# A change to a kernel

A Trainium2 kernel in raw Bass. Each change is traced through the code before it is run; then its result is given, and at the end why.

## The inputs

From the reference program:

~~~python
kernel_name = 'mk_sandwich_d1_jaxref_r4_cb061b'
_drawn_inputs = setup_inputs
def setup_inputs(seed: int=0):
    np.random.seed(seed)
    _w = jnp.asarray
    def _L0_attn_setup():
        import jax, jax.numpy as jnp
        import numpy as np
        import math
        DIM = 256
        HEADS = 16
        HEAD_DIM = DIM // HEADS
        B, N = (1, 1024)
        key = jax.random.key(seed)
        k1, k2, k3, k4 = jax.random.split(key, 4)
        content = jax.random.normal(k1, (B, N, DIM), dtype=jnp.float32)
        Wq = jnp.eye(DIM, dtype=jnp.float32) + 0.02 * jax.random.normal(k2, (DIM, DIM), dtype=jnp.float32)
        Wk = jnp.eye(DIM, dtype=jnp.float32) + 0.02 * jax.random.normal(k3, (DIM, DIM), dtype=jnp.float32)
        Wv = jnp.eye(DIM, dtype=jnp.float32) + 0.02 * jax.random.normal(k4, (DIM, DIM), dtype=jnp.float32)
        return {'content': content, 'Wq': Wq, 'Wk': Wk, 'Wv': Wv}
    _L0_attn_in = _L0_attn_setup()
    def _L0_ffn_setup():
        import jax, jax.numpy as jnp
        import numpy as np
        B, S, D = (4, 512, 256)
        E, K = (8, 2)
        DFF = 4 * D
        key = jax.random.key(seed)
        k1, k2, k3, k4 = jax.random.split(key, 4)
        x = jax.random.normal(k1, (B, S, D), dtype=jnp.float32)
        router_w = jax.random.normal(k2, (D, E), dtype=jnp.float32) * (1.0 / np.sqrt(D))
        w_fc = jax.random.normal(k3, (E, D, DFF), dtype=jnp.float32) * (1.0 / np.sqrt(D))
        w_proj = jax.random.normal(k4, (E, DFF, D), dtype=jnp.float32) * (1.0 / np.sqrt(DFF))
        return {'x': x, 'router_w': router_w, 'w_fc': w_fc, 'w_proj': w_proj}
    _L0_ffn_in = _L0_ffn_setup()
    _d = {'L0_attn_content': _L0_attn_in['content'], 'L0_attn_Wq': _L0_attn_in['Wq'], 'L0_attn_Wk': _L0_attn_in['Wk'], 'L0_attn_Wv': _L0_attn_in['Wv'], 'L0_ffn_router_w': _L0_ffn_in['router_w'], 'L0_ffn_w_fc': _L0_ffn_in['w_fc'], 'L0_ffn_w_proj': _L0_ffn_in['w_proj']}
    _x0 = _d['L0_attn_content']
    _d['L0_attn_content'] = jax.random.normal(jax.random.fold_in(jax.random.key(seed), 1), (4, 1024, 256), dtype=_x0.dtype)
    del _x0
    return _d
def setup_inputs(seed=0):
    import zlib
    import numpy as np
    out = dict(_drawn_inputs(seed))
    spreads = {}
    factors = {}
    for name, (base, spread) in spreads.items():
        noise = np.random.default_rng([zlib.crc32(name.encode()), seed]).standard_normal(out[name].shape)
        drawn = base * np.exp(spread * noise) if base else spread * noise
        out[name] = jnp.asarray(drawn.astype(out[name].dtype))
    for name, factor in factors.items():
        out[name] = (out[name] * factor).astype(out[name].dtype)
    return out
~~~

## The kernel

This version passes the check below. Parts that the changes do not touch are left out, as marked.

~~~python
import concourse.bass as bass
from concourse import mybir
from contextlib import ExitStack
def sandwich(nc, x_d, wq_d, wk_d, wv_d, router_d, wfc_d, wproj_d, out_d):
    F32, BF16, I32, U32 = mybir.dt.float32, mybir.dt.bfloat16, mybir.dt.int32, mybir.dt.uint32
    ACT = mybir.ActivationFunctionType
    ALU = mybir.AluOpType
    AX = mybir.AxisListType
    ds = bass.ds
    P = 128
    NB, N, D = x_d.shape
    H, DH = 16, D // 16
    KC = D // P
    QT = N // P
    NH = NB * H
    TT = NB * QT
    E, _, FF = wfc_d.shape
    FC = FF // P
    TOPK = 2
    NT = TT * TOPK + E - 1
    REG = NB * N + P
    CT = 512
    TPC = CT // P
    CPB = N // CT
    TERMS = 6
    SROWS = TERMS * DH
    Q_SCALE = DH ** -0.5
    EPS = 1e-5
    WSTEP = KC * FF
    assert WSTEP == FC * D and CPB == 2 and N == 1024
    qk_d = nc.dram_tensor("qk_parts", [2, 3, NB * D, N], BF16, kind="Internal").ap()
    xs_d = nc.dram_tensor("expert_in", [E * REG, D], F32, kind="Internal").ap()
    ys_d = nc.dram_tensor("expert_out", [NT * P, D], F32, kind="Internal").ap()
# ... lines 34 to 36 left out
    with ctx:
        def sb(name, shape, dt=F32):
            return ctx.enter_context(nc.sbuf_tensor(name, shape, dt))
        def sem(name):
            return ctx.enter_context(nc.semaphore(name))
# ... lines 42 to 45 left out
        KB = 256
        GH = 4
        NSL = 3
        VW = DH + 1
        GQK = GH * 2 * KB
# ... lines 51 to 54 left out
        qs = [sl[:, 0:GQK].bitcast(BF16).rearrange("p (h n) -> p h n", h=GH) for sl in slots]
        ks = [sl[:, GQK:2 * GQK].bitcast(BF16).rearrange("p (h n) -> p h n", h=GH) for sl in slots]
        NET = 4
# ... lines 58 to 81 left out
        resid = [pb[:, o + s * CT:o + (s + 1) * CT] for s in range(2)]
        ident = sb("ident", [P, P])
        stats = sb("stats", [P, 2, TPC, 6])
        mv = sb("mv", [P, 2, TPC, 2])
        std = sb("std", [P, 2, TPC])
        rstd = sb("rstd", [P, 2, TPC])
        negmax = sb("negmax", [P, 2, QT])
        vone = sb("vone", [P, VW])
        rden = sb("rden", [P, QT, 4])
        mparts = sb("mparts", [P, 2, 3, QT], BF16)
        mres = sb("mres", [P, 2, QT])
        zero8 = sb("zero8", [P, QT])
        mT = sb("mT", [P, P], BF16)
        dmask = sb("dmask", [P, QT])
        identb = sb("identb", [P, P], BF16)
        warm = sb("warm", [P, 2])
        pause = sb("pause", [P, 1])
        causal = sb("causal", [P, P])
        cst0 = sb("cst0", [P, 1])
        router = sb("router", [P, KC, E])
        rt = sb("rt", [P, N])
        po_sb = rt[:, 0:N]
        TE = TPC * E
# ... lines 105 to 143 left out
        NG = 8
        ym = yx_f if NB == 4 else pa
        o = 0
        def piece(n):
            nonlocal o
            o += n
            return ym[:, o - n:o]
# ... lines 151 to 156 left out
        ps = ctx.enter_context(nc.psum_tensor("ps", [P, 8, 512], F32))
        def bk(i):
            return ps[:, i, :]
# ... lines 160 to 173 left out
        s_p2 = sem("s_p2")
        s_p3 = sem("s_p3")
        s_st = [sem(f"s_st{g}") for g in range(4)]
        s_v = sem("s_v")
        s_ve = sem("s_ve")
        s_wfc = sem("s_wfc")
        s_ld = [sem(f"s_ld{i}") for i in range(NSL)]
        s_S = sem("s_S")
        s_max = sem("s_max")
        s_sp = sem("s_sp")
        s_mtp = sem("s_mtp")
        s_mtc = sem("s_mtc")
        s_ex = sem("s_ex")
        s_vc = sem("s_vc")
        s_ST = sem("s_ST")
        s_expB = sem("s_expB")
        s_mask = sem("s_mask")
        s_pv = sem("s_pv")
        s_poz = sem("s_poz")
        s_poc = sem("s_poc")
        s_T4 = sem("s_T4")
        s_rc = sem("s_rc")
        s_norm = sem("s_norm")
# ... lines 197 to 240 left out
        s_o = sem("s_o")
        s_out = [sem(f"s_out{i}") for i in range(NG)]
        s_warm = sem("s_warm")
        block = ctx.enter_context(nc.Block())
        U = GH * QT
        NGR = NH // GH
        MROW = 96
        MR = 3 * QT
        assert SROWS == MROW and N == 1024 and NGR == 16 and QT == 8
        S_ORDER = (0, 7, 6, 1, 2, 5, 4, 3)
        BURSTS = tuple((i, hf) for hf in range(2) for i in range(QT))
        NBU = len(BURSTS)
        NCH = NBU * GH
        LAG_M, LAG_E, LAG_B, LAG_P = 9, 10, 7, 2
        NPC = 2
        def diagonal(b):
            i, hf = BURSTS[b]
            return hf == i // 4
        def upper(b):
            i, hf = BURSTS[b]
            return min(max((i + 1) * P - hf * 512, 0), 512)
        NDG = sum(diagonal(b) for b in range(NBU))
        at_chunk = [U + LAG_B + U * c // NCH for c in range(NCH)]
        at_mask = [at_chunk[GH * b + GH - 1] for b in range(NBU)]
        at_piece = [at_mask[n // NPC] + LAG_P + n % NPC for n in range(NPC * NBU)]
        ends = [max(b for b in range(NBU) if BURSTS[b][1] == hf) for hf in range(2)]
        at_poc = [at_piece[NPC * b + NPC - 1] + 1 for b in ends]
        at_turn = [x + 2 for x in at_poc]
        at_norm = [x + 2 for x in at_turn]
        def segments(b, piece):
            up = upper(b)
            if up == 0:
                return [("v", 256 * piece, 256 * piece + 256)]
            if not diagonal(b):
                return [("n", 256 * piece, 256 * piece + 256)]
            masked = ("d", up - P, up)
            return {128: [[("n", 0, 128), masked], [("v", 128, 512)]],
                    256: [[("n", 0, 256), masked], [("v", 256, 512)]],
                    384: [[("n", 0, 384)], [("v", 384, 512), masked]],
                    512: [[("n", 0, 256)], [("n", 256, 512), masked]]}[up][piece]
        at_m = [QT * hl + LAG_M for hl in range(GH)]
        at_parts = [QT * hl + QT for hl in range(GH)]
        at_ex = [QT * hl + LAG_E for hl in range(GH)]
        AT_VH = U - 2
        def due(at, k):
            return [(n, x // U) for n, x in enumerate(at) if x % U == k]
        events = [(c, back) for k in range(U) for c, back in due(at_chunk, k)]
        assert len(events) % 2 == 0 and NCH % 2 == 0
        at_event = {c: n for n, (c, back) in enumerate(events)}
        def ebank(c):
            return 4 + at_event[c] % 2
        def live(p, back):
            return not isinstance(p, int) or 0 <= p - back < NGR
        def free_bank(pe, p, c):
            m, pp = at_event[c] - 2, p
            while True:
                if m < 0:
                    m, pp = m + len(events), pp - 1
                    if isinstance(pp, int) and pp < 0:
                        return
                cc, back = events[m]
                if not live(pp, back):
                    m -= 2
                    continue
                pe.wait_ge(s_expB, NCH * (pp - back) + cc + 1)
                return
        PV0 = [at_piece[NPC * (b + 1 - QT)] for b in ends]
        for hl, x in enumerate(at_m):
            hf = hl in (1, 2)
            assert all((x - y) % U < (PV0[hf] - y) % U for y in (at_norm[hf] + 1,))
        assert [x // U for x in at_norm] == [1, 2] and [x // U for x in PV0] == [1, 1]
        M_BANK = (6, 7, 7, 6)
        M_BEFORE_PV = (GH + 1, GH + 3)
        CRT, CRP = 5, 3
        NCONST = 26
        def wait_pos(eng, s, v):
            if isinstance(v, int) and v <= 0:
                return
            eng.wait_ge(s, v)
        def groups(eng, body):
            for p in range(NSL):
                body(p, p)
            with eng.Fori(0, (NGR - 1 - NSL) // NSL) as r:
                for u in range(NSL):
                    body(NSL * r + (NSL + u), u)
            for p in range(NGR - 1, NGR + 2):
                body(p, p % NSL)
        def chunk_steps(eng, step):
            for cc in range(CPB):
                step(0, cc, NB > 1 or cc + 1 < CPB)
            if NB > 2:
                with eng.Fori(1, NB - 1) as b:
                    for cc in range(CPB):
                        step(b, cc, True)
            if NB > 1:
                for cc in range(CPB):
                    step(NB - 1, cc, cc + 1 < CPB)
        @block.sync
        def _(sp):
# ... lines 340 to 344 left out
            def store_parts(b, cc):
                c = CPB * b + cc
                for g in range(4):
                    sp.wait_ge(s_p3, 4 * c + g + 1)
                    ty, cg = divmod(g, KC)
                    sp.dma_start(qk_d[ty, :, ds(b * D + cg * P, P), cc * CT:(cc + 1) * CT]
                                 .rearrange("s r t -> r s t"), parts[g]).then_inc(s_st[g], 16)
            def load_next(b, cc):
                sp.wait_ge(s_xt, KC * (CPB * b + cc + 1))
                sp.dma_start(xc[cc], x_t[:, ds((CPB * (b + 1) + cc) * TPC, TPC), :]).then_inc(s_x[cc], 16)
# ... lines 355 to 359 left out
            Q_TERMS, K_TERMS = (0, 1, 2, 0, 1, 0), (0, 0, 0, 1, 1, 2)
            def load_group(g, u):
                for ty, (dst, terms) in enumerate(((qs[u], Q_TERMS), (ks[u], K_TERMS))):
                    for r, part in enumerate(terms):
                        sp.dma_start(dst[r * DH:(r + 1) * DH, :, :],
                                     qk_d[ty, part, ds(g * (GH * DH), GH * DH), :].rearrange("(h d) n -> d h n", d=DH))\
                          .then_inc(s_ld[u], 16)
            for cc in range(CPB):
                store_parts(NB - 1, cc)
# ... lines 369 to 381 left out
            def load_wfc(c):
                sp.dma_start(wfc_s[:, c:c + 1, :], wfc_v[:, c:c + 1, :]).then_inc(s_wfc, 16)
            with sp.Fori(0, (NGR - 1 - NSL) // NSL) as r:
                for u in range(NSL):
                    sp.wait_ge(s_ST, NCH * (NSL * r + (u + 1)))
                    load_group(NSL * r + (NSL + u), u)
            sp.wait_ge(s_ST, NCH * (NGR - NSL))
            load_group(NGR - 1, (NGR - 1) % NSL)
            sp.wait_ge(s_pv, NBU * NGR)
            for c in range(E * KC):
                load_wfc(c)
# ... lines 393 to 400 left out
            def fetch(t, s):
                at = sp.value_load(row[0:1, ds(t, 1)], min_val=0, max_val=E * REG - P)
                sp.dma_start(xslot[s], xs_d[ds(at, P), :]).then_inc(s_xs[s], 16)
# ... lines 404 to 408 left out
            def store_tile(t, s):
                sp.wait_ge(s_yo, t + 1)
                sp.dma_start(ys_d[ds(t * P, P), :], yslot[s]).then_inc(s_ys[s], 16)
            def load_tile(t, s):
                sp.wait_ge(s_mt, t - 1)
                fetch(t, s)
            load_tile(2, 0)
            NL = (NT - 3) // 2
# ... lines 417 to 431 left out
        def _(pool):
# ... lines 433 to 474 left out
            def split(b, cc):
                for g in range(4):
                    n = 4 * (CPB * b + cc) + g
                    pool.wait_ge(s_p2, n + 1)
                    pool.tensor_tensor(parts[g][:, 2, :], resid[g % 2], parts[g][:, 1, :],
                                       ALU.subtract).then_inc(s_p3, 1)
# ... lines 481 to 484 left out
            def body(p, u):
                for k in range(U):
                    for hl, back in due(at_parts, k):
                        if not live(p, back):
                            continue
                        h, s = GH * (p - back) + hl, hl % 2
                        nm, parts_ = negmax[:, s, :], mparts[:, s]
                        pool.wait_ge(s_max, QT * h + QT)
                        wait_pos(pool, s_mtp, h - 1)
                        pool.tensor_tensor(parts_[:, 0, :], nm, zero8[:, :], ALU.add).then_inc(s_sp, 1)
                        pool.wait_ge(s_sp, 4 * h + 1)
                        pool.tensor_tensor(mres[:, s, :], nm, parts_[:, 0, :], ALU.subtract).then_inc(s_sp, 1)
                        pool.wait_ge(s_sp, 4 * h + 2)
                        pool.tensor_tensor(parts_[:, 1, :], mres[:, s, :], zero8[:, :], ALU.add).then_inc(s_sp, 1)
                        pool.wait_ge(s_sp, 4 * h + 3)
                        pool.tensor_tensor(parts_[:, 2, :], mres[:, s, :], parts_[:, 1, :],
                                           ALU.subtract).then_inc(s_sp, 1)
                    for hl, back in due(at_ex, k):
                        if not live(p, back):
                            continue
                        h = GH * (p - back) + hl
                        pool.wait_ge(s_mtc, h + 1)
                        pool.tensor_tensor(qs[(u - back) % NSL][MROW:MROW + MR, hl, :]
                                           .rearrange("p (i q) -> p i q", i=QT),
                                           mT[MROW:MROW + MR, :].unsqueeze(1).to_broadcast([MR, QT, P]),
                                           dmask[MROW:MROW + MR, :].unsqueeze(2).to_broadcast([MR, QT, P]),
                                           ALU.mult).then_inc(s_ex, 1)
                        pool.wait_ge(s_ex, h + 1)
                    if k == AT_VH and live(p, 0):
                        wait_pos(pool, s_pv, NBU * (p - 2))
                        pool.tensor_copy(vh[u][:, :, :, 0:DH].rearrange("p h i d -> p (h i) d"),
                                         v_sb[:, ds(p * (GH * QT * DH), GH * QT * DH)]
                                         .rearrange("p (i d) -> p i d", d=DH)).then_inc(s_vc, 1)
                        pool.wait_ge(s_vc, p + 1)
                    for b, back in due(at_mask, k):
                        if not live(p, back) or not diagonal(b):
                            continue
                        g = p - back
                        pool.wait_ge(s_expB, NCH * g + GH * (b + 1))
                        wait_pos(pool, s_pv, NBU * g + b - NET + 1)
                        q = upper(b) - P
                        pool.tensor_tensor(md_sb[b % NET], et_sb[b % NET][:, :, q:q + P], causal[:, :].unsqueeze(1).to_broadcast([P, GH, P]),
                                           ALU.mult).then_inc(s_mask, 1)
                        pool.wait_ge(s_mask, NDG * g + sum(diagonal(x) for x in range(b + 1)))
            groups(pool, body)
            pool.wait_ge(s_xin, 16)
            pool.wait_ge(s_norm, 2 * NGR)
            pool.memset(zero, 0.0).then_inc(s_zero, 1)
            def add_x1(g):
                pool.wait_ge(s_y2, g + 1)
                pool.tensor_tensor(x1[:, g * TPC:(g + 1) * TPC, :], x1[:, g * TPC:(g + 1) * TPC, :],
                                   yx[:, g * TPC:(g + 1) * TPC, :], ALU.add).then_inc(s_add, 1)
            def scatter(g):
                pool.wait_ge(s_x2, g + 1)
                pool.wait_ge(s_pos, g + 1)
                for t in range(g * TPC, (g + 1) * TPC):
                    for j in range(TOPK):
                        pool.indirect_dma_start(out=xs_d, in_=yx[:, t, :], in_offset=None,
                                                out_offset=bass.IndirectOffsetOnAxis(ap=pos_in[:, j, t:t + 1], axis=0))\
                            .then_inc(s_sc, 16)
            G = TT // TPC
# ... lines 546 to 562 left out
        def _(act):
            act.wait_ge(s_zero, 1)
            nc.scalar.activation(warm[:, 0:1], cst0[:, 0:1], ACT.Sqrt).then_inc(s_warm, 1)
            def root_c(n, s):
                act.wait_ge(s_var, n + 1)
                nc.scalar.activation(std[:, s, :], mv[:, s, :, 1], ACT.Sqrt).then_inc(s_std, 1)
            def copy_xn(n, s):
                act.wait_ge(s_xt, KC * n + 1)
                wait_pos(act, s_v, 2 * (n - 1))
                nc.scalar.copy(xnT[s][:, 0, :], bk(0)).then_inc(s_xta, 1)
            def project(b, cc, nxt):
                c = CPB * b + cc
                for g in range(4):
# ... lines 576 to 578 left out
                    wait_pos(act, s_st[g], 16 * c)
                    nc.scalar.mul(parts[g][:, 0, :], bk(2 + g), Q_SCALE if g < KC else 1.0).then_inc(s_p1, 1)
                if nxt:
                    copy_xn(c + 1, 1 - cc)
# ... lines 583 to 593 left out
            act.wait_ge(s_warm, 1)
            nc.scalar.activation(warm[:, 1:2], cst0[:, 0:1], ACT.Exp).then_inc(s_warm, 1)
            def body(p, u):
                for k in range(U):
                    for hl, back in due(at_m, k):
                        if not live(p, back):
                            continue
                        h = GH * (p - back) + hl
                        act.wait_ge(s_mtp, h + 1)
                        wait_pos(act, s_ex, h)
                        nc.scalar.copy(mT[MROW:MROW + MR, :],
                                       bk(M_BANK[hl])[MROW:MROW + MR, 0:P]).then_inc(s_mtc, 1)
                    for c, back in due(at_chunk, k):
                        if not live(p, back):
                            continue
                        g, (b, hl) = p - back, divmod(c, GH)
                        act.wait_ge(s_ST, NCH * g + c + 1)
                        wait_pos(act, s_pv, NBU * g + b - NET + 1)
                        nc.scalar.activation(et_sb[b % NET][:, hl, :], bk(ebank(c)), ACT.Exp).then_inc(s_expB, 1)
            groups(act, body)
            act.wait_ge(s_warm, 2)
            nc.scalar.activation(warm[:, 0:1], cst0[:, 0:1], ACT.Sqrt).then_inc(s_warm, 1)
            def root_y(g):
                act.wait_ge(s_vary, g + 1)
                nc.scalar.activation(std[:, 0, :], mv[:, 0, :, 1], ACT.Sqrt).then_inc(s_stdy, 1)
            def root_x(g):
                act.wait_ge(s_varx, g + 1)
                nc.scalar.activation(std[:, 1, :], mv[:, 1, :, 1], ACT.Sqrt).then_inc(s_stdx, 1)
            def copy_x2(g):
                for kc in range(KC):
                    act.wait_ge(s_x2t, KC * g + kc + 1)
                    nc.scalar.copy(x2T[:, kc, :], bk(kc)).then_inc(s_x2e, 1)
            G = TT // TPC
# ... lines 627 to 638 left out
            act.wait_ge(s_d2, TT // TPC)
            nc.scalar.activation(gtmp[:, :], gtmp[:, :], ACT.Exp).then_inc(s_ex2, 1)
            nc.scalar.activation(warm[:, 1:2], cst0[:, 0:1], ACT.Gelu).then_inc(s_warm, 1)
            def mix(t):
                for hf in range(2):
                    act.wait_ge(s_fc, 2 * t + hf + 1)
                    wait_pos(act, s_ht, 2 * t)
                    nc.scalar.activation(hid[:, hf * 512:(hf + 1) * 512], bk(1 + hf), ACT.Gelu).then_inc(s_ge, 1)
                act.wait_ge(s_ht, 2 * t + 1)
                wait_pos(act, s_pr, t)
                nc.scalar.copy(hidT[:, 0:4, :], bk(3).rearrange("p (c t) -> p c t", c=4)).then_inc(s_hea, 1)
# ... lines 650 to 660 left out
        def _(pe):
            pe.wait_ge(s_ident, 1)
            pe.wait_ge(s_w, 64)
            def turn(n, s):
                pe.wait_ge(s_xn, n + 1)
                for kc in range(KC):
                    wait_pos(pe, (s_xta, s_xtd)[kc], n)
                    for t in range(TPC):
                        ins = nc.tensor.transpose(bk(kc)[:, t * P:(t + 1) * P], xc[s][:, t, kc * P:(kc + 1) * P],
                                                  ident[:, :])
                    ins.then_inc(s_xt, 1)
# ... lines 672 to 687 left out
                        for kc in range(KC):
                            ins = nc.tensor.matmul(bk(6 + j)[:, t * D:(t + 1) * D],
                                                   xnT[cc][:, kc, (2 * j + t) * P:(2 * j + t + 1) * P],
                                                   wqkv[:, 2, kc, :], start=(kc == 0), stop=(kc == KC - 1))
                    ins.then_inc(s_v, 1)
            turn(0, 0)
            chunk_steps(pe, project)
            pe.wait_ge(s_res, 4 * NB * CPB)
            pe.wait_ge(s_ve, 2 * NB * CPB)
            def body(p, u):
                for k in range(U):
                    for b, back in due(at_turn, k):
                        if not live(p, back):
                            continue
                        pe.wait_ge(s_poc, 2 * (p - back) + b + 1)
                        for t in range(4):
                            ins = nc.tensor.transpose(bk(6 + b)[:, t * P:(t + 1) * P],
                                                      po_sb[:, (4 * b + t) * P:(4 * b + t + 1) * P], ident[:, :])
                        ins.then_inc(s_T4, 1)
                    if live(p, 0):
                        hl, i = k // QT, S_ORDER[k % QT]
                        if k == 0:
                            pe.wait_ge(s_ld[u], 16 * 2 * TERMS * ((p - u) // NSL + 1) if isinstance(p, int) else
                                       (16 * 2 * TERMS // NSL) * (p + (NSL - u)))
                        wait_pos(pe, s_max, U * p + k - 1)
                        for hf in range(2):
                            ins = nc.tensor.matmul(bk(2 * (k % 2) + hf), qs[u][0:SROWS, hl, i * P:(i + 1) * P],
                                                   ks[u][0:SROWS, hl, hf * 512:(hf + 1) * 512], start=True, stop=True)
                        ins.then_inc(s_S, 1)
                    for hl, back in due(at_m, k):
                        if not live(p, back):
                            continue
                        h = GH * (p - back) + hl
                        pe.wait_ge(s_sp, 4 * h + 4)
                        wait_pos(pe, s_norm, 2 * (p - 2) + M_BANK[hl] - 5 if not isinstance(p, int) or p >= 2 else 0)
                        nc.tensor.matmul(bk(M_BANK[hl])[MROW:MROW + MR, 0:P],
                                         mparts[:, hl % 2].rearrange("p s i -> p (s i)"), identb[:, :],
                                         start=True, stop=True).then_inc(s_mtp, 1)
                    for n, (c, back) in enumerate(due(at_chunk, k)):
                        if n == 1:
                            pieces(p, u, k)
                        if not live(p, back):
                            continue
                        g, (b, hl) = p - back, divmod(c, GH)
                        v, (i, hf) = (u - back) % NSL, BURSTS[b]
                        if b == 0:
                            pe.wait_ge(s_ex, GH * g + hl + 1)
                        free_bank(pe, p, c)
                        nc.tensor.matmul(bk(ebank(c)),
                                         ks[v][0:MROW + MR, hl, i * P:(i + 1) * P],
                                         qs[v][0:MROW + MR, hl, hf * 512:(hf + 1) * 512],
                                         start=True, stop=True).then_inc(s_ST, 1)
            def pieces(p, u, k):
                for n, back in due(at_piece, k):
                    if not live(p, back):
                        continue
                    b, piece = divmod(n, NPC)
                    g, v, (i, hf) = p - back, (u - back) % NSL, BURSTS[b]
                    et, out = et_sb[b % NET], bk(6 + hf)
                    if b == 0 and piece == 0:
                        pe.wait_ge(s_vc, g + 1)
                    if i == 0 and piece == 0:
                        wait_pos(pe, s_norm, 2 * (g - 1) + hf + 1)
                        pe.wait_ge(s_mtc, min(GH * g + M_BEFORE_PV[hf], NH) if isinstance(g, int) else
                                   GH * g + M_BEFORE_PV[hf])
                    if piece == 0:
                        pe.wait_ge(s_expB, NCH * g + GH * (b + 1))
                    for n, (kind, q0, q1) in enumerate(segments(b, piece)):
                        if kind == "d":
                            pe.wait_ge(s_mask, NDG * g + sum(diagonal(x) for x in range(b + 1)))
                        for hl in range(GH):
                            rows, lhs, rhs = {
                                "v": (VW, vh[v][:, hl, i, :], et[:, hl, q0:q1]),
                                "n": (VW, vone[:, :], et[:, hl, q0:q1]),
                                "d": (DH, vh[v][:, hl, i, 0:DH], md_sb[b % NET][:, hl, :])}[kind]
                            ins = nc.tensor.matmul(out[32 * hl:32 * hl + rows, q0:q1], lhs, rhs,
                                                   start=(i == 0 and piece == 0 and n == 0), stop=False, skip_group_check=True)
                    if piece == NPC - 1:
                        ins.then_inc(s_pv, 1)
            pe.wait_ge(s_poz, 1)
            pe.wait_ge(s_const, NCONST)
            groups(pe, body)
            pe.wait_ge(s_expB, NCH * NGR)
            pe.wait_ge(s_max, QT * NH)
            pe.wait_ge(s_norm, 2 * NGR)
            def route(g):
                pe.wait_ge(s_x2, g + 1)
                for kc in range(KC):
                    wait_pos(pe, s_x2e, KC * g + kc - 1)
# ... lines 777 to 788 left out
            def count(g):
                pe.wait_ge(s_oh, g + 1)
                wait_pos(pe, s_rp, CRP * (g - 1) + 1 if g else 0)
                nc.tensor.matmul(rank[:, g * TPC:(g + 1) * TPC, :], lower[:, :], oh_bf[:, g * TPC:(g + 1) * TPC, :],
                                 start=(g == 0), stop=False, skip_group_check=True)
                for t in range(g * TPC, (g + 1) * TPC):
                    ins = nc.tensor.matmul(rank[:, t + 1:TT + 1, :], ones[:, :],
                                           oh_bf[:, t, :].unsqueeze(1).to_broadcast([P, TT - t, E]),
                                           start=False, stop=(t == TT - 1), skip_group_check=True)
                ins.then_inc(s_rank, 1)
            G = TT // TPC
# ... lines 800 to 806 left out
            def transpose_x(t, s):
                pe.wait_ge(s_xs[s], 16 * (t // 2 + 1) if isinstance(t, int) else t * 8 + 8 * (2 - s))
                wait_pos(pe, s_me, t)
                for kc in range(KC):
                    ins = nc.tensor.transpose(bk(0)[:, kc * P:(kc + 1) * P], xslot[s][:, kc * P:(kc + 1) * P],
                                              ident[:, :])
                ins.then_inc(s_mt, 1)
            def first_product(t, off):
                pe.wait_ge(s_me, t + 1)
                for hf in range(2):
                    wait_pos(pe, s_ge, 2 * t + hf - 1)
                    for kc in range(KC):
                        ins = nc.tensor.matmul(bk(1 + hf), xsT[:, kc, :],
                                               wfc[:, ds(off + (kc * FF + hf * 512), 512)],
                                               start=(kc == 0), stop=(kc == KC - 1))
                    ins.then_inc(s_fc, 1)
            def transpose_h(t):
                for hf in range(2):
                    pe.wait_ge(s_ge, 2 * t + hf + 1)
                    wait_pos(pe, (s_hea, s_hed)[hf], t)
                    for c in range(4):
                        ins = nc.tensor.transpose(bk(3 + hf)[:, c * P:(c + 1) * P],
                                                  hid[:, (4 * hf + c) * P:(4 * hf + c + 1) * P], ident[:, :])
                    ins.then_inc(s_ht, 1)
            def second_product(t, s, off):
                wait_pos(pe, s_yo, t - 1)
                pe.wait_ge(s_hea, t + 1)
                for c in range(FC):
                    if c == FC // 2:
                        pe.wait_ge(s_hed, t + 1)
                    ins = nc.tensor.matmul(bk(5 + s)[:, 0:D], hidT[:, c, :], arena[:, ds(off + c * D, D)],
                                           start=(c == 0), stop=(c == FC - 1))
                ins.then_inc(s_pr, 1)
            def expert(t):
                return pe.value_load(tab[0:1, ds(t, 1)], min_val=0, max_val=(E - 1) * WSTEP)
            def step(t, s, first=False, last=False):
                if not first:
                    transpose_h(t - 1)
                if not last:
                    first_product(t, expert(t))
                    if not (isinstance(t, int) and t == NT - 1):
                        transpose_x(t + 1, 1 - s)
                if not first:
                    second_product(t - 1, 1 - s, expert(t - 1))
# ... lines 851 to 863 left out
        def _(dve):
            def ln_stats(src, s, n, s_chain, chain0, s_out_):
                for t in range(n):
                    nc.vector.bn_stats(stats[:, s, t, :], src[t]).then_inc(s_chain, 1)
                dve.wait_ge(s_chain, chain0 + n)
                nc.vector.memset(pause[:, :], 0.0)
                for t in range(n):
                    nc.vector.bn_aggr(mv[:, s, t, :], stats[:, s, t, :]).then_inc(s_chain, 1)
                dve.wait_ge(s_chain, chain0 + 2 * n)
                nc.vector.tensor_scalar(mv[:, s, 0:n, 1], mv[:, s, 0:n, 1], EPS, None, ALU.add).then_inc(s_out_, 1)
            def ln_apply(dst, src, s, n, s_chain, chain1):
                nc.vector.reciprocal(rstd[:, s, 0:n], std[:, s, 0:n]).then_inc(s_chain, 1)
                dve.wait_ge(s_chain, chain1)
                for t in range(n):
                    ins = nc.vector.tensor_scalar(dst[t], src[t], mv[:, s, t, 0:1], rstd[:, s, t:t + 1],
                                                  ALU.subtract, ALU.mult)
                return ins
            CH = 2 * TPC + 1
            def stats_c(n, s, have):
                dve.wait_ge(s_x[s], have)
                ln_stats([xc[s][:, t, :] for t in range(TPC)], s, TPC, s_bn, CH * n, s_var)
            def apply_c(n, s):
                rows = [xc[s][:, t, :] for t in range(TPC)]
                dve.wait_ge(s_std, n + 1)
                ln_apply(rows, rows, s, TPC, s_bn, CH * (n + 1)).then_inc(s_xn, 1)
            def copy_xn(n, s):
                dve.wait_ge(s_xt, KC * (n + 1))
                wait_pos(dve, s_v, 2 * (n - 1))
                nc.vector.tensor_copy(xnT[s][:, 1, :], bk(1)).then_inc(s_xtd, 1)
# ... lines 893 to 915 left out
            def body(p, u):
                for k in range(U):
                    if live(p, 0):
                        hl, i = k // QT, S_ORDER[k % QT]
                        dve.wait_ge(s_S, U * p + k + 1)
                        if k % QT == 0:
                            wait_pos(dve, s_sp, 4 * (GH * p + hl - 1))
                        nc.vector.tensor_reduce(negmax[:, hl % 2, i:i + 1], ps[:, 2 * (k % 2):2 * (k % 2) + 2, :],
                                                AX.XY, ALU.max, negate=True).then_inc(s_max, 1)
                    for b, back in due(at_poc, k):
                        if not live(p, back):
                            continue
                        g = p - back
                        dve.wait_ge(s_pv, NBU * g + ends[b] + 1)
                        wait_pos(dve, s_T4, 2 * (g - 1) + b + 1)
                        nc.vector.tensor_copy(po_sb[:, b * 512:(b + 1) * 512], bk(6 + b)).then_inc(s_poc, 1)
                    for b, back in due(at_norm, k):
                        if not live(p, back):
                            continue
                        g = p - back
                        o4 = bk(6 + b).rearrange("p (i h r) -> p i h r", i=4, h=GH)
                        sl = slice(4 * b, 4 * b + 4)
                        dve.wait_ge(s_T4, 2 * g + b + 1)
                        nc.vector.reciprocal(rden[:, sl, :], o4[:, :, :, DH]).then_inc(s_rc, 1)
                        dve.wait_ge(s_rc, 2 * g + b + 1)
                        hh, bb = (GH * g) % H, (GH * g) // H
                        dst = yx[:, ds(bb * QT + 4 * b, 4), ds(hh * DH, GH * DH)]
                        nc.vector.tensor_tensor(dst.rearrange("p i (h d) -> p i h d", h=GH), o4[:, :, :, 0:DH],
                                                rden[:, sl, :].unsqueeze(3).to_broadcast([P, 4, GH, DH]),
                                                ALU.mult).then_inc(s_norm, 1)
            groups(dve, body)
            dve.wait_ge(s_norm, 2 * NGR)
            dve.wait_ge(s_xin, 16)
            G = TT // TPC
            def rows(buf, g):
                return [buf[:, ds(g * TPC + t, 1), :] for t in range(TPC)]
            def stats_y(g):
                ln_stats(rows(yx, g), 0, TPC, s_bny, CH * g, s_vary)
            def apply_y(g):
                dve.wait_ge(s_stdy, g + 1)
                ln_apply(rows(yx, g), rows(yx, g), 0, TPC, s_bny, CH * (g + 1)).then_inc(s_y2, 1)
            def stats_x(g):
                dve.wait_ge(s_add, g + 1)
                ln_stats(rows(x1, g), 1, TPC, s_bnx, CH * g, s_varx)
            def apply_x(g):
                dve.wait_ge(s_stdx, g + 1)
                ln_apply(rows(yx, g), rows(x1, g), 1, TPC, s_bnx, CH * (g + 1)).then_inc(s_x2, 1)
            rank = bk(3)[:, 0:(TT + 1) * E].rearrange("p (t e) -> p t e", e=E)
            def choose(g):
# ... lines 965 to 987 left out
                nc.vector.tensor_tensor(oh_bf[:, tiles, :], oh[:, 0, tiles, :], oh[:, 1, tiles, :],
                                        ALU.add).then_inc(s_oh, 1)
            def place(g):
                tiles, n = ds(g * TPC, TPC), CRP * g
                dve.wait_ge(s_rank, g + 1)
                nc.vector.tensor_tensor(slot_e, rank[:, tiles, :], region[:, :].unsqueeze(1).to_broadcast([P, TPC, E]),
                                        ALU.add).then_inc(s_rp, 1)
                dve.wait_ge(s_rp, n + 1)
                for j in range(TOPK):
# ... lines 997 to 1004 left out
            def group(g, third, fourth):
                stats_y(g)
                stats_x(g - 1)
                apply_y(g)
                apply_x(g - 1)
                if third:
                    choose(g - 2)
                if fourth:
                    place(g - 3)
# ... lines 1014 to 1029 left out
            def link(ins):
                n_r[0] += 1
                ins.then_inc(s_r, 1)
                dve.wait_ge(s_r, n_r[0])
# ... lines 1034 to 1075 left out
            def copy_x(t):
                dve.wait_ge(s_mt, t + 1)
                wait_pos(dve, s_fc, 2 * t)
                nc.vector.tensor_copy(xsT[:, :, :], bk(0)[:, 0:KC * P].rearrange("p (k t) -> p k t", k=KC))\
                  .then_inc(s_me, 1)
            def copy_h(t):
                dve.wait_ge(s_ht, 2 * t + 2)
                wait_pos(dve, s_pr, t)
                nc.vector.tensor_copy(hidT[:, 4:8, :], bk(4).rearrange("p (c t) -> p c t", c=4)).then_inc(s_hed, 1)
            def copy_y(t, s):
                dve.wait_ge(s_pr, t + 1)
                if not isinstance(t, int) or t >= 2:
                    dve.wait_ge(s_ys[s], 16 * (t // 2) if isinstance(t, int) else 8 * t - 8 * s)
                nc.vector.tensor_copy(yslot[s], bk(5 + s)[:, 0:D]).then_inc(s_yo, 1)
            def mix(t, s):
                if not isinstance(t, int) or t >= 1:
                    copy_h(t - 1)
                if not isinstance(t, int) or t < NT - 1:
                    copy_x(t + 1)
                if not isinstance(t, int) or t >= 1:
                    copy_y(t - 1, 1 - s)
# ... lines 1097 to 1147 left out
_INS = ['L0_attn_content', 'L0_attn_Wq', 'L0_attn_Wk', 'L0_attn_Wv', 'L0_ffn_router_w', 'L0_ffn_w_fc', 'L0_ffn_w_proj']
def kernel(**inputs):
# ... lines 1150 to 1155 left out
    for name in _INS:
        a = _np.ascontiguousarray(inputs[name])
        arrays[f"in_{name}"] = a
        args.append(nc.dram_tensor(f"in_{name}", a.shape, _mybir.dt.from_np(a.dtype), kind="ExternalInput").ap())
    shape = inputs[_INS[0]].shape
    args.append(nc.dram_tensor("out_0", shape, _mybir.dt.float32, kind="ExternalOutput").ap())
# ... lines 1162 to 1165 left out
~~~

## The check

Each version is built for the chip and then run in the instruction-level simulator with its race detector on. The run must end, and the outputs must be finite and agree with the reference within bounds. A version can fail by a data race, a semaphore race, a deadlock, NaN or inf, wrong values, a read of memory that it has not written, or a refusal by the build. The simulator fills memory that was never written with NaN and refuses most reads of bytes that still belong to an earlier tile. The race detector takes semaphore waits and drains, with what follows from them, as order. Queue order serves between TensorE's matmuls and transposes, except in the row-tile case below; on another engine it does not order a compute instruction's write after an earlier compute instruction's read, whatever the distance. It also counts as data races, when nothing orders them, two engines on one PSUM bank and 32-partition quadrant, reads included; two matmuls from different row tiles of one tiling mode into one bank and quadrant; and two Pool instructions in which different Q7 cores both read or both write the same 16 partitions, the cores being counted from each operand's start partition. A wait on an engine's compute instruction covers its earlier compute instructions. Most reads of SBUF or PSUM bytes last written under another tensor's name are refused, padding included.

## Change 1, to the kernel above

~~~diff
--- before.py
+++ after.py
@@ -88,6 +88,8 @@
         negmax = sb("negmax", [P, 2, QT])
         vone = sb("vone", [P, VW])
         rden = sb("rden", [P, QT, 4])
+        den_u = sb("den_u", [P, NSL, GH, QT // 2])
+        den_t = sb("den_t", [P, QT // 2, 4])
         mparts = sb("mparts", [P, 2, 3, QT], BF16)
         mres = sb("mres", [P, 2, QT])
         zero8 = sb("zero8", [P, QT])
@@ -180,6 +182,8 @@
         s_ld = [sem(f"s_ld{i}") for i in range(NSL)]
         s_S = sem("s_S")
         s_max = sem("s_max")
+        s_up = sem("s_up")
+        s_dt = sem("s_dt")
         s_sp = sem("s_sp")
         s_mtp = sem("s_mtp")
         s_mtc = sem("s_mtc")
@@ -247,11 +251,12 @@
         MROW = 96
         MR = 3 * QT
         assert SROWS == MROW and N == 1024 and NGR == 16 and QT == 8
-        S_ORDER = (0, 7, 6, 1, 2, 5, 4, 3)
-        BURSTS = tuple((i, hf) for hf in range(2) for i in range(QT))
+        HQ = QT // 2
+        S_ORDER = (0, 7, 1, 6, 2, 5, 3, 4)
+        BURSTS = tuple((i, 0) for i in range(HQ)) + tuple((i, 1) for i in range(QT))
         NBU = len(BURSTS)
         NCH = NBU * GH
-        LAG_M, LAG_E, LAG_B, LAG_P = 9, 10, 7, 2
+        LAG_M, LAG_E, LAG_B = 9, 10, 6
         NPC = 2
         def diagonal(b):
             i, hf = BURSTS[b]
@@ -260,9 +265,12 @@
             i, hf = BURSTS[b]
             return min(max((i + 1) * P - hf * 512, 0), 512)
         NDG = sum(diagonal(b) for b in range(NBU))
-        at_chunk = [U + LAG_B + U * c // NCH for c in range(NCH)]
+        CHUNKS_IN_4 = (0, 0, 1, 2, 2, 3)
+        PIECES_IN_4 = (4, 5, 7)
+        at_chunk = [U + LAG_B + 4 * (c // 6) + CHUNKS_IN_4[c % 6] for c in range(NCH)]
         at_mask = [at_chunk[GH * b + GH - 1] for b in range(NBU)]
-        at_piece = [at_mask[n // NPC] + LAG_P + n % NPC for n in range(NPC * NBU)]
+        at_piece = [U + LAG_B + 4 * (n // 3) + PIECES_IN_4[n % 3] for n in range(NPC * NBU)]
+        assert all(at_piece[NPC * b] >= at_mask[b] + 2 for b in range(NBU))
         ends = [max(b for b in range(NBU) if BURSTS[b][1] == hf) for hf in range(2)]
         at_poc = [at_piece[NPC * b + NPC - 1] + 1 for b in ends]
         at_turn = [x + 2 for x in at_poc]
@@ -304,13 +312,15 @@
                     continue
                 pe.wait_ge(s_expB, NCH * (pp - back) + cc + 1)
                 return
-        PV0 = [at_piece[NPC * (b + 1 - QT)] for b in ends]
+        begins = [min(b for b in range(NBU) if BURSTS[b][1] == hf) for hf in range(2)]
+        pv0 = [at_piece[NPC * b] for b in begins]
+        M_BANK = (6, 7, 6, 6)
+        M_BEFORE_PV = (GH + 1, GH + 2)
+        M_AFTER_NORM = (2, 2, 1, 2)
         for hl, x in enumerate(at_m):
-            hf = hl in (1, 2)
-            assert all((x - y) % U < (PV0[hf] - y) % U for y in (at_norm[hf] + 1,))
-        assert [x // U for x in at_norm] == [1, 2] and [x // U for x in PV0] == [1, 1]
-        M_BANK = (6, 7, 7, 6)
-        M_BEFORE_PV = (GH + 1, GH + 3)
+            hf = M_BANK[hl] - 6
+            assert 0 < (x - at_norm[hf]) % U < (pv0[hf] - at_norm[hf]) % U
+            assert M_AFTER_NORM[hl] == (at_norm[hf] + (x - at_norm[hf]) % U) // U
         CRT, CRP = 5, 3
         NCONST = 26
         def wait_pos(eng, s, v):
@@ -610,6 +620,14 @@
                         act.wait_ge(s_ST, NCH * g + c + 1)
                         wait_pos(act, s_pv, NBU * g + b - NET + 1)
                         nc.scalar.activation(et_sb[b % NET][:, hl, :], bk(ebank(c)), ACT.Exp).then_inc(s_expB, 1)
+                    if live(p, 0) and k % 2 == 1:
+                        hl, i = k // QT, S_ORDER[(k - 1) % QT]
+                        assert i < HQ
+                        act.wait_ge(s_max, U * p + k)
+                        if k == 1:
+                            wait_pos(act, s_dt, p - 2)
+                        nc.scalar.activation(bk(1), bk(1), ACT.Exp, bias=negmax[:, hl % 2, i:i + 1],
+                                             accum_out=den_u[:, u, hl, i:i + 1]).then_inc(s_up, 1)
             groups(act, body)
             act.wait_ge(s_warm, 2)
             nc.scalar.activation(warm[:, 0:1], cst0[:, 0:1], ACT.Sqrt).then_inc(s_warm, 1)
@@ -694,49 +712,18 @@
             chunk_steps(pe, project)
             pe.wait_ge(s_res, 4 * NB * CPB)
             pe.wait_ge(s_ve, 2 * NB * CPB)
-            def body(p, u):
-                for k in range(U):
-                    for b, back in due(at_turn, k):
-                        if not live(p, back):
-                            continue
-                        pe.wait_ge(s_poc, 2 * (p - back) + b + 1)
-                        for t in range(4):
-                            ins = nc.tensor.transpose(bk(6 + b)[:, t * P:(t + 1) * P],
-                                                      po_sb[:, (4 * b + t) * P:(4 * b + t + 1) * P], ident[:, :])
-                        ins.then_inc(s_T4, 1)
-                    if live(p, 0):
-                        hl, i = k // QT, S_ORDER[k % QT]
-                        if k == 0:
-                            pe.wait_ge(s_ld[u], 16 * 2 * TERMS * ((p - u) // NSL + 1) if isinstance(p, int) else
-                                       (16 * 2 * TERMS // NSL) * (p + (NSL - u)))
-                        wait_pos(pe, s_max, U * p + k - 1)
-                        for hf in range(2):
-                            ins = nc.tensor.matmul(bk(2 * (k % 2) + hf), qs[u][0:SROWS, hl, i * P:(i + 1) * P],
-                                                   ks[u][0:SROWS, hl, hf * 512:(hf + 1) * 512], start=True, stop=True)
-                        ins.then_inc(s_S, 1)
-                    for hl, back in due(at_m, k):
-                        if not live(p, back):
-                            continue
-                        h = GH * (p - back) + hl
-                        pe.wait_ge(s_sp, 4 * h + 4)
-                        wait_pos(pe, s_norm, 2 * (p - 2) + M_BANK[hl] - 5 if not isinstance(p, int) or p >= 2 else 0)
-                        nc.tensor.matmul(bk(M_BANK[hl])[MROW:MROW + MR, 0:P],
-                                         mparts[:, hl % 2].rearrange("p s i -> p (s i)"), identb[:, :],
-                                         start=True, stop=True).then_inc(s_mtp, 1)
-                    for n, (c, back) in enumerate(due(at_chunk, k)):
-                        if n == 1:
-                            pieces(p, u, k)
-                        if not live(p, back):
-                            continue
-                        g, (b, hl) = p - back, divmod(c, GH)
-                        v, (i, hf) = (u - back) % NSL, BURSTS[b]
-                        if b == 0:
-                            pe.wait_ge(s_ex, GH * g + hl + 1)
-                        free_bank(pe, p, c)
-                        nc.tensor.matmul(bk(ebank(c)),
-                                         ks[v][0:MROW + MR, hl, i * P:(i + 1) * P],
-                                         qs[v][0:MROW + MR, hl, hf * 512:(hf + 1) * 512],
-                                         start=True, stop=True).then_inc(s_ST, 1)
+            def chunk(p, u, c, back):
+                if not live(p, back):
+                    return
+                g, (b, hl) = p - back, divmod(c, GH)
+                v, (i, hf) = (u - back) % NSL, BURSTS[b]
+                if b == 0:
+                    pe.wait_ge(s_ex, GH * g + hl + 1)
+                free_bank(pe, p, c)
+                nc.tensor.matmul(bk(ebank(c)),
+                                 ks[v][0:MROW + MR, hl, i * P:(i + 1) * P],
+                                 qs[v][0:MROW + MR, hl, hf * 512:(hf + 1) * 512],
+                                 start=True, stop=True).then_inc(s_ST, 1)
             def pieces(p, u, k):
                 for n, back in due(at_piece, k):
                     if not live(p, back):
@@ -764,6 +751,43 @@
                                                    start=(i == 0 and piece == 0 and n == 0), stop=False, skip_group_check=True)
                     if piece == NPC - 1:
                         ins.then_inc(s_pv, 1)
+            def body(p, u):
+                for k in range(U):
+                    for b, back in due(at_turn, k):
+                        if not live(p, back):
+                            continue
+                        pe.wait_ge(s_poc, 2 * (p - back) + b + 1)
+                        for t in range(4):
+                            ins = nc.tensor.transpose(bk(6 + b)[:, t * P:(t + 1) * P],
+                                                      po_sb[:, (4 * b + t) * P:(4 * b + t + 1) * P], ident[:, :])
+                        ins.then_inc(s_T4, 1)
+                    if live(p, 0):
+                        hl, i = k // QT, S_ORDER[k % QT]
+                        if k == 0:
+                            pe.wait_ge(s_ld[u], 16 * 2 * TERMS * ((p - u) // NSL + 1) if isinstance(p, int) else
+                                       (16 * 2 * TERMS // NSL) * (p + (NSL - u)))
+                        wait_pos(pe, s_max, U * p + k - 1)
+                        for hf in range(2):
+                            if hf == 1 and k % 2 == 0:
+                                wait_pos(pe, s_up, U // 2 * p + k // 2)
+                            ins = nc.tensor.matmul(bk(2 * (k % 2) + hf), qs[u][0:SROWS, hl, i * P:(i + 1) * P],
+                                                   ks[u][0:SROWS, hl, hf * 512:(hf + 1) * 512], start=True, stop=True)
+                        ins.then_inc(s_S, 1)
+                    for hl, back in due(at_m, k):
+                        if not live(p, back):
+                            continue
+                        h = GH * (p - back) + hl
+                        pe.wait_ge(s_sp, 4 * h + 4)
+                        past = p - M_AFTER_NORM[hl]
+                        wait_pos(pe, s_norm, 2 * past + M_BANK[hl] - 5 if not isinstance(p, int) or past >= 0 else 0)
+                        nc.tensor.matmul(bk(M_BANK[hl])[MROW:MROW + MR, 0:P],
+                                         mparts[:, hl % 2].rearrange("p s i -> p (s i)"), identb[:, :],
+                                         start=True, stop=True).then_inc(s_mtp, 1)
+                    todo = due(at_chunk, k)
+                    chunk(p, u, *todo[0])
+                    pieces(p, u, k)
+                    for c, back in todo[1:]:
+                        chunk(p, u, c, back)
             pe.wait_ge(s_poz, 1)
             pe.wait_ge(s_const, NCONST)
             groups(pe, body)
@@ -932,11 +956,17 @@
                     for b, back in due(at_norm, k):
                         if not live(p, back):
                             continue
-                        g = p - back
+                        g, v = p - back, (u - back) % NSL
                         o4 = bk(6 + b).rearrange("p (i h r) -> p i h r", i=4, h=GH)
                         sl = slice(4 * b, 4 * b + 4)
                         dve.wait_ge(s_T4, 2 * g + b + 1)
-                        nc.vector.reciprocal(rden[:, sl, :], o4[:, :, :, DH]).then_inc(s_rc, 1)
+                        if b == 0:
+                            dve.wait_ge(s_up, U // 2 * (g + 1))
+                            nc.vector.tensor_tensor(den_t[:, :, :], o4[:, :, :, DH],
+                                                    den_u[:, v].rearrange("p h i -> p i h"), ALU.add).then_inc(s_dt, 1)
+                            dve.wait_ge(s_dt, g + 1)
+                        nc.vector.reciprocal(rden[:, sl, :], den_t[:, :, :] if b == 0 else o4[:, :, :, DH])\
+                          .then_inc(s_rc, 1)
                         dve.wait_ge(s_rc, 2 * g + b + 1)
                         hh, bb = (GH * g) % H, (GH * g) // H
                         dst = yx[:, ds(bb * QT + 4 * b, 4), ds(hh * DH, GH * DH)]
~~~

### Trace

1. Hunks in order.
- SBUF: `den_u` [P,3,4,4] and `den_t` [P,4,4], fp32, 192 B and 64 B a partition.
- Semaphores `s_up`, `s_dt`.
- `S_ORDER`, `BURSTS` (16 to 12), the lags and the position tables.
- `begins`, `pv0`, `M_BANK` (6,7,6,6), `M_BEFORE_PV`, `M_AFTER_NORM`, asserts.
- ScalarE: an Exp in place on bank 1 with `accum_out` into `den_u`.
- TensorE: body moved below `pieces`, chunk code made a function, an `s_up` wait added, the M wait changed.
- VectorE: `den_t` = bank 6 denominators + `den_u`, before the reciprocal for b == 0.

2. Tables. U=32, NBU=12, NCH=48, NDG=8. `at_chunk` is 38 + 4*(c//6) + offset: c=0 at 38, c=47 at 38+28+3=69. That is 32 positions, two chunks at even k and one at odd k, so `todo[0]` always exists. `at_piece`: n=0 at 42, n=23 at 73. The assert: b=0 has 42 >= 40+2; b=1 45 >= 42+2; b=2 47 >= 45+2; b=3 50 >= 48+2, then the pattern repeats every 8 steps. `ends`=(3,11), so `at_poc`=(52,74), `at_turn`=(54,76), `at_norm`=(56,78); `pv0`=(42,53). The last norm of group 15 falls at 480+78=558=32*17+14, inside the final p=17.

3. M asserts. hl0: (9-56)%32=17, less than (42-56)%32=18; (56+17)//32=2. hl1: (17-78)%32=3 < 7; 81//32=2. hl2: 1 < 18; 57//32=1. hl3: 9 < 18; 65//32=2. All equal `M_AFTER_NORM`, so the build's asserts hold.

4. Is the removed work replaced exactly? Removed bursts are (4..7, hf 0), whose `segments` are only "n", denominators of queries 0..511 over keys 512..1023. With `S_ORDER`=(0,7,1,6,2,5,3,4), even k computes query tiles 0..3 into banks 0 and 1; bank 1 holds keys 512..1023. ScalarE at k=1,3,5,7 takes `S_ORDER[(k-1) % QT]` = 0,1,2,3, each head. Bias `negmax` is minus the row maximum, the same shift that the chunks receive through mT. Partition is the query within its tile, and `o4` after the transposes also has partition = query, with axes (i, h). `den_u[:, v].rearrange("p h i -> p i h")` matches them. The value is right.

5. Bank 1 ordering. Could ScalarE meet VectorE's maximum there? `act.wait_ge(s_max, U * p + k)` with odd k covers the reduce of step k-1, which reads banks 0,1; the reduce of step k reads 2,3. Could the next S matmul overwrite bank 1 early? At even k, hf=1, TensorE waits `U // 2 * p + k // 2`: at p=0,k=2 that is 1, the exp of step 1; at p=1,k=0 it is 16, all of group 0; at p=15,k=30 it is 255. hf=0 writes bank 0 only, after the reduce of k-2. VectorE's next read of bank 1 follows `s_S`, which follows that wait. After the groups, route's use of low banks follows `s_norm`, whose group 15 norm waited for `s_up` 256. The order closes.

6. `negmax` write after ScalarE's read: slot hl%2 is rewritten two heads later. VectorE's reduce there waits `s_S`, which TensorE raised after `s_up` counts covering every earlier head. Ordered.

7. `den_u` slot reuse: group p overwrites what p-3 left. `wait_pos(act, s_dt, p - 2)` at k=1 means adds of groups 0..p-3 finished; that add stands at 32(p-3)+56, long before. Reading side: b=0 has back 1, `v=(u-1)%3` is group g's slot, and `s_up` 16*(g+1) covers all sixteen columns. Every column is written before its first read.

8. `den_t`: the add is followed by `dve.wait_ge(s_dt, g + 1)` before the reciprocal reads. The next group's write follows `dve.wait_ge(s_rc, 2 * g + b + 1)`, which covers that read. One input is PSUM and one SBUF, which the Trainium skill's PSUM page allows; it limits VectorE to one PSUM tensor input.

9. Bank 6 M reuse: hl2 at 25, hl3 at 33, hl0 at 41 are all bank 6. Can hl3 overwrite before ScalarE copied hl2? The copy at k=25 precedes the exp of k=25 on ScalarE, and TensorE at k=26 waits for that exp's `s_up`. Likewise the hl3 copy at k=1 precedes the `s_up` awaited at k=2, before hl0 at 9. Final head 63 runs at p=16,k=1 after hl2 of p=15,k=25, already covered at k=26.

10. M against PV and norm. Bank 6, hl2 at 32p+25 waits `s_norm` 2(p-1)+1, the norm at 32p+24. hl0 at 32p+9 and hl3 at 32p+1 wait 2(p-2)+1, the norm at 32p-8. PV of group p-1 opens at 32p+10 with `s_mtc` 4g+5, thus hl0 copied. Bank 7: hl1 at 32p+17 waits 2(p-2)+2, the norm at 32p+14; PV opens at 32p+21 with `s_mtc` 4g+6. No M clears has_written bits during an open accumulation.

11. Bank 4/5 alternation: events k=0..5 hold c=39..47, nine events, so c=0 is event 9, bank 5, and waits for event 7, c=46 of group p-2. Event 0 waits for event 46 of p-1, c=37 of group p-2. The second chunk of an even step needs the odd step's single exp. All are earlier steps.

12. et and md slots: NET=4 divides 12. b=4 starts at 48, burst 0's pieces end at 43; the next group's b=0 at 70 needs burst 8, ending at 65; b=3 at 78 needs burst 11, ending at 73. Diagonal bursts are 0..3 and 8..11, agreeing with the mask counts.

13. Deadlock? TensorE at even k needs ScalarE through step k-1, which needs TensorE's M and chunks of step k-1 and its earlier pieces (`s_pv`), already issued, VectorE's reduce of step k-2 and its older `den_t` add (`s_dt`), and Pool's older work. hl2's tight wait at 25 needs VectorE step 24, which needs the turn at 22 and S at 24. VectorE's `s_up` wait at 56 concerns exps ended by 31. No cycle appears. Loads wait `s_ST` 48 per group, matching NCH.

14. Legality and space: the Exp on a fp32 PSUM bank in place, with a [P,1] fp32 SBUF bias, is a form that the skill's activation-table page supports, accumulator output included. The page says the accumulator adds along the free dim; it does not say how `accum_out` treats old destination bytes. Growth is 256 B; the total is partly left out.

15. Weighing: no access found unordered and no value lost. The riskiest new access is the in-place Exp on bank 1 between reduce and the next S, closed by `wait_pos(pe, s_up, U // 2 * p + k // 2)`. The remaining doubts are unseen space and `accum_out`. The forecast is a pass.

Verdict before the run: it passes the check (chance of passing: 87 in 100).

### Result

The version passed the check. It also gave the right result on a Trainium2 chip.

## Why change 1 passed

A near version deadlocked:

~~~text
DeadlockException: Deadlock detected!
simulate(): machine quiescent with 50 timeline(s) still parked — deadlock:
  core 0 I-11000: parked on SemWait { wait: SyncWait { sync_type: semaphore, id: 136, ant_name: Some("s_ST"), wait_mode: sem_ge_reg, wait_value: None, wait_reg: Some("SP_tmp_241") }, receive_overhead_ns: 0 }
  core 0 I-2520: parked on SemWait { wait: SyncWait { sync_type: semaphore, id: 139, ant_name: Some("s_pv"), wait_mode: sem_ge_imm, wait_value: Some(2), wait_reg: None }, receive_overhead_ns: 8 }
[cut]
~~~

From that version to this one (the hunks that bear on the fault; one other is left out):

~~~diff
--- before.py
+++ after.py
@@ -745,45 +784,9 @@
                                          mparts[:, hl % 2].rearrange("p s i -> p (s i)"), identb[:, :],
                                          start=True, stop=True).then_inc(s_mtp, 1)
-                    for n, (c, back) in enumerate(due(at_chunk, k)):
-                        if n == 1:
-                            pieces(p, u, k)
-                        if not live(p, back):
-                            continue
-                        g, (b, hl) = p - back, divmod(c, GH)
-                        v, (i, hf) = (u - back) % NSL, BURSTS[b]
-                        if b == 0:
-                            pe.wait_ge(s_ex, GH * g + hl + 1)
-                        free_bank(pe, p, c)
-                        nc.tensor.matmul(bk(ebank(c)),
-                                         ks[v][0:MROW + MR, hl, i * P:(i + 1) * P],
-                                         qs[v][0:MROW + MR, hl, hf * 512:(hf + 1) * 512],
-                                         start=True, stop=True).then_inc(s_ST, 1)
-            def pieces(p, u, k):
-                for n, back in due(at_piece, k):
-                    if not live(p, back):
-                        continue
-                    b, piece = divmod(n, NPC)
-                    g, v, (i, hf) = p - back, (u - back) % NSL, BURSTS[b]
-                    et, out = et_sb[b % NET], bk(6 + hf)
-                    if b == 0 and piece == 0:
-                        pe.wait_ge(s_vc, g + 1)
-                    if i == 0 and piece == 0:
-                        wait_pos(pe, s_norm, 2 * (g - 1) + hf + 1)
-                        pe.wait_ge(s_mtc, min(GH * g + M_BEFORE_PV[hf], NH) if isinstance(g, int) else
-                                   GH * g + M_BEFORE_PV[hf])
-                    if piece == 0:
-                        pe.wait_ge(s_expB, NCH * g + GH * (b + 1))
-                    for n, (kind, q0, q1) in enumerate(segments(b, piece)):
-                        if kind == "d":
-                            pe.wait_ge(s_mask, NDG * g + sum(diagonal(x) for x in range(b + 1)))
-                        for hl in range(GH):
-                            rows, lhs, rhs = {
-                                "v": (VW, vh[v][:, hl, i, :], et[:, hl, q0:q1]),
-                                "n": (VW, vone[:, :], et[:, hl, q0:q1]),
-                                "d": (DH, vh[v][:, hl, i, 0:DH], md_sb[b % NET][:, hl, :])}[kind]
-                            ins = nc.tensor.matmul(out[32 * hl:32 * hl + rows, q0:q1], lhs, rhs,
-                                                   start=(i == 0 and piece == 0 and n == 0), stop=False, skip_group_check=True)
-                    if piece == NPC - 1:
-                        ins.then_inc(s_pv, 1)
+                    todo = due(at_chunk, k)
+                    chunk(p, u, *todo[0])
+                    pieces(p, u, k)
+                    for c, back in todo[1:]:
+                        chunk(p, u, c, back)
             pe.wait_ge(s_poz, 1)
             pe.wait_ge(s_const, NCONST)
~~~

The new tables leave one chunk at every odd step, while pieces fall on odd steps too: `at_piece` begins 42, 43, 45, 46, 47, 49, 50, 51, 53, 54. The fragile place is therefore where `pieces(p, u, k)` is called. In this version it stands outside any chunk loop, after `chunk(p, u, *todo[0])`, so it runs at every step.

The near version called it only under `if n == 1:` inside the chunk loop. At odd steps that never happens, so the pieces are never issued. Bursts 0, 2 and 3 have their closing pieces at 43, 49 and 51, so their `ins.then_inc(s_pv, 1)` is missing; burst 1, at 46, raises `s_pv` to 1.

The parked wait for `s_pv` at 2 fits only ScalarE's `NBU * g + b - NET + 1` with g=0, b=5, that is chunk 20 at position 51. Burst 4, at 54, could supply the second increment. TensorE likely stops first at position 52 on `s_up` 26, the exp that ScalarE queues behind chunk 20. The sync engine's parked `s_ST` wait follows.

The rule comes from the code: every increment counted on must be issued before the issuing engine waits for work that its consumer queues behind the wait for that increment. In the kernel before the change every step had two chunks spread evenly (64 over 32), which protected the same `if n == 1:`.

The trace in hindsight. The forecast was right. Step 2 came nearest to the decisive fact: it counted "two chunks at even k and one at odd k" and noted that `todo[0]` always exists, but did not say that pieces fall on odd steps too and so need a call that is reached on those steps. Step 13 then found no cycle. The pass settles the doubts of step 14, unseen space and `accum_out`, for this kernel; the chip result also shows the in-place Exp on bank 1 giving right values.

To carry over. When a schedule table changes how many items fall on each step, check that other work nested in that item loop under an index test is still reached on every step that carries it, above all the instruction that carries an increment.
